# A change to a kernel

A Trainium2 kernel in raw Bass. Each change is traced through the code before it is run; then its result is given, and at the end why.

## The inputs

From the reference program:

~~~python
kernel_name = 'mk_conv_seq_d2_conv_nchw1024_r4_e644af'
~~~

The reference program's inputs, by name, type and shape:

~~~text
x: float32 [4, 256, 16, 16]
L0_conv_w1: float32 [64, 256, 1, 1]
L0_conv_gn1_scale: float32 [64]
L0_conv_gn1_bias: float32 [64]
L0_conv_w_off: float32 [27, 64, 3, 3]
L0_conv_b_off: float32 [27]
L0_conv_w2: float32 [64, 64, 3, 3]
L0_conv_gn2_scale: float32 [64]
L0_conv_gn2_bias: float32 [64]
L0_conv_w3: float32 [256, 64, 1, 1]
L0_conv_gn3_scale: float32 [256]
L0_conv_gn3_bias: float32 [256]
L1_conv_w1: float32 [64, 256, 1, 1]
L1_conv_peg_w: float32 [64, 1, 3, 3]
L1_conv_peg_b: float32 [64]
L1_conv_w2: float32 [64, 64, 3, 3]
L1_conv_w3: float32 [256, 64, 1, 1]
L1_conv_bn1_g: float32 [64]
L1_conv_bn1_b: float32 [64]
L1_conv_bn1_m: float32 [64]
L1_conv_bn1_v: float32 [64]
L1_conv_bn2_g: float32 [64]
L1_conv_bn2_b: float32 [64]
L1_conv_bn2_m: float32 [64]
L1_conv_bn2_v: float32 [64]
L1_conv_bn3_g: float32 [256]
L1_conv_bn3_b: float32 [256]
L1_conv_bn3_m: float32 [256]
L1_conv_bn3_v: float32 [256]
~~~

## The kernel

This version passes the check below. Parts that the changes do not touch are left out, as marked.

~~~python
from contextlib import ExitStack
import concourse.bass as bass
from concourse import mybir
P = 128
B, C, H, W = 4, 256, 16, 16
HALVES = 2
B2 = B // HALVES
N = H * W
CB = 64
TAPS = 9
OFF = 3 * TAPS
OFF_ROWS = 32
CH = C // P
PIX = B2 * N
NQ = N // P
T = B2 * NQ
ROWS_Q = H // NQ
PER_SLOT = 3
SLOT_OF = (1, 2, 0)
TURNS = TAPS // PER_SLOT
TAPS_A = 5
BANK = 512
V_MAIN = BANK // CB
UNITS = T * HALVES
ROOT_AT, NORMALISE_AT = 20, 22
WHOLE = UNITS - HALVES
THIRDS = tuple((i, j) for i in range(WHOLE) for j in range(TURNS)) + tuple(
    (WHOLE + h, j) for j in range(TURNS) for h in range(HALVES))
def third_after(t, k):
    return THIRDS.index((HALVES * t + 1, k // PER_SLOT)) + 1
def products_before(i, j):
    return i + 1 if i < WHOLE else WHOLE + HALVES * j + i - WHOLE + 1
HP, WP = H + 2, W + 2
EPS = 1e-5
QMAX = float(2 ** 15 - 1)
LEAST_MAX = 1e-12
ROUND = 1.5 * 2.0 ** 23
LAST_WHOLE = (1, 1)
SQRT2 = 1.4142135623730951
LEAST_POWER = 2.0 ** -14
# ... lines 41 to 45 left out
ALU = mybir.AluOpType
ACT = mybir.ActivationFunctionType
AX_X = mybir.AxisListType.X
(V_GN1S, V_GN1B, V_GN2S, V_GN2B, V_GN3S, V_GN3B, V_PEGB, V_BOFF, V_BNG, V_BNB, V_BNM, V_BNV) = (
    0, 1, 2, 3, 4, 8, 12, 13, 14, 18, 22, 26)
V_COLS = 30
Q_W1, Q_PEG, Q_W2, Q_W3 = 0, CH * CB, CH * CB + TAPS, CH * CB + TAPS + TAPS * CB
Q_COLS = Q_W3 + C
C_FOLD, C_COORD, C_ID, C_AVG8, C_DEV8 = 0, CB, CB + H, CB + H + P, CB + H + 2 * P
C_COLS = C_DEV8 + P
PIECES = ((0, 0, 0, 2), (1, 0, 0, 2), (0, 1, 0, 2), (1, 1, 0, 2))
IDLE = (7, 2, 3, 4, 8, 5, 1, 7, 7, 5, 0, 6, 0, 6, 0, 2, 0, 3)
def build(nc, x, first, pairs, consts, woff, grid, w2, w3, wq, out):
    with ExitStack() as ctx:
        def sb(name, shape, dt=F32):
            return ctx.enter_context(nc.sbuf_tensor(name, shape, dt))
        def ps(name, shape):
            return ctx.enter_context(nc.psum_tensor(name, shape, F32))
        def sem(name):
            return ctx.enter_context(nc.semaphore(name))
# ... lines 66 to 72 left out
        ident = consts_sb[:, C_ID:C_ID + P]
        avg8 = consts_sb[:, C_AVG8:C_AVG8 + P]
        dev8 = consts_sb[:, C_DEV8:C_DEV8 + P]
        fold = consts_sb[:, C_FOLD:C_FOLD + CB]
        coord = consts_sb[:, C_COORD:C_COORD + H]
# ... lines 78 to 89 left out
        feat_flat = sb("feat_flat", [P, PIX])
        om_sb = sb("om_sb", [P, PIX])
        omt_sb = sb("omt_sb", [P, B2, NQ, HALVES, OFF_ROWS])
        mask = sb("mask", [P, B2, NQ, HALVES, TAPS])
        hats = sb("hats", [P, T, HALVES, 2, TAPS, H])
        g_rows = [sb(f"g_rows{i}", [P, TAPS, H, W]) for i in range(3)]
        g_cols = [[sb(f"g_cols{t}{h}", [P, TAPS * NQ, P]) for h in range(HALVES)] for t in range(T)]
        v_sb = sb("v_sb", [P, B, NQ, TAPS, CB])
        feat2 = sb("feat2", [P, B2, N])
        spent = [g_cols[0][h][:].rearrange("p k n -> p (k n)") for h in range(HALVES)]
        SIZE = CH * PIX * HALVES
        def pieces(t):
            return t.rearrange("p (c b h n) -> p c b h n", c=CH, b=B2, h=HALVES)
        y0 = pieces(spent[0][:, 0:SIZE])
        act = sb("act", [P, B2, N])
        quot, res = (pieces(g_cols[1][h][:].rearrange("p k n -> p (k n)")[:, 0:SIZE]) for h in range(HALVES))
        pads = [sb(f"pad{i}", [P, B2, HALVES, HP, WP], BF16) for i in range(2)]
        raw = sb("raw", [P, B2, N])
        zeros = sb("zeros", [P, BANK], BF16)
        zero_sb = sb("zero_sb", [P, 1])
        one_sb = sb("one_sb", [P, 1])
        minus_round = sb("minus_round", [P, 1])
        eps_sb = sb("eps_sb", [P, 1])
        stats = sb("stats", [P, B2, 4, 6])
        mv = sb("mv", [P, B2, 4, 2])
        var = sb("var", [P, B2, 4])
        dev_sb = sb("dev_sb", [P, B2, 4])
        std = sb("std", [P, B2, 4])
        rstd = sb("rstd", [P, B2, 4])
        gn_scale = sb("gn_scale", [P, B2, 4])
        mean_gamma = sb("mean_gamma", [P, B2, 4])
        gn_bias = sb("gn_bias", [P, B2, 4])
        bn_std = sb("bn_std", [P, 4])
        bn_inv = sb("bn_inv", [P, 4])
        bn_off = sb("bn_off", [P, 4])
        piece_max = sb("piece_max", [P, B2, 4])
        mx = sb("mx", [P, 5, B2])
        unused = sb("unused", [P, B2 * P])
        least_scale = sb("least_scale", [P, 1])
        first_max = sb("first_max", [P, 5])
        first_scale = sb("first_scale", [P, 5])
        q_inv = sb("q_inv", [P, 5])
        q_scale = sb("q_scale", [P, 5])
        q_floor = sb("q_floor", [P, 1])
        bn_minus = sb("bn_minus", [P, 2])
        bn_mul = sb("bn_mul", [P, 4])
        slot = [ps(f"slot{i}", [P, 2 * BANK]) for i in range(3)]
        both_acc = ps("acc", [P, B2 * BANK])
        acc = [both_acc[:, BANK * b2:BANK * b2 + BANK] for b2 in range(B2)]
        small = [slot[2][:, BANK * b2:BANK * b2 + BANK] for b2 in range(B2)]
        first_in, pairs_in, consts_in, woff_in, grid_in, w2_in, w3_in, wq_in, stored = (
            sem(n) for n in ("first_in", "pairs_in", "consts_in", "woff_in", "grid_in", "w2_in", "w3_in", "wq_in", "stored"))
# ... lines 142 to 147 left out
        mv_ready = sem("mv_ready")
        sums_done = sem("sums_done")
        sq_ready = sem("sq_ready")
        sq_done = sem("sq_done")
        var_ready = sem("var_ready")
        std_ready = sem("std_ready")
        gn_ready = sem("gn_ready")
        feat_ready = sem("feat_ready")
# ... lines 156 to 180 left out
        max_ready = sem("max_ready")
        max_spread = sem("max_spread")
        relu_ready = sem("relu_ready")
        quot_ready = sem("quot_ready")
# ... lines 185 to 191 left out
        sum_ready = sem("sum_ready")
        half_ready = sem("half_ready")
        res_ready = sem("res_ready")
        chain = sem("dve_chain")
        block = ctx.enter_context(nc.Block())
        def window(tile, b2, k):
            dy, dx = k // 3, k % 3
            return tile[:, b2, dy:dy + H, dx:dx + W]
        def inner(tile, b2):
            return tile[:, b2, 1:1 + H, 1:1 + W]
        def image(t):
            return t.rearrange("p (y x) -> p y x", y=H)
        def conv3_out(c, h, b2):
            if b2 == 1 and c == 0:
                return acc[h][:, 0:N]
            bank = c * (1 - b2)
            return slot[h][:, BANK * bank:BANK * bank + N]
        def vars_of(b2):
            return acc[0][:, 0:4] if b2 == 0 else slot[1][:, BANK:BANK + 4]
        def sums_of(n, b2):
            return acc[0][:, N:N + 8] if n == 3 else small[b2][:, 0:8]
        SPREADS = (0, 1, 3, 4, 5)
        def spread_of(n, b2):
            return small[b2][:, P:2 * P]
        def last_out(c, b2):
            return ((slot[0], slot[1]), (both_acc, slot[2]))[b2][c][:].rearrange("p (h n) -> p h n", h=HALVES)[:, :, 0:N]
        def rows(h):
            return slice(CB * h, CB * h + CB)
        def flat(t):
            return t.rearrange("p h n -> p (h n)")
        x_v = x.rearrange("(h b) (c p) n -> b c p h n", h=HALVES, c=CH)
        out_v = out.rearrange("(h b) (c p) n -> b c p h n", h=HALVES, c=CH)
        @block.sync
        def _(sp):
            sp.dma_start(first_sb[:], first).then_inc(first_in, 16)
            sp.dma_start(x_sb[:, 1, 0], x_v[0, 1]).then_inc(x_in[0][1], 16)
            sp.dma_start(pairs_sb[:], pairs).then_inc(pairs_in, 16)
            for c in range(CH):
                sp.dma_start(x_sb[:, c, 1], x_v[1, c]).then_inc(x_in[1][c], 16)
            sp.dma_start(woff_sb[:], woff).then_inc(woff_in, 16)
            sp.dma_start(grid_sb[:], grid).then_inc(grid_in, 16)
            sp.dma_start(consts_sb[:], consts).then_inc(consts_in, 16)
            sp.dma_start(w2_sb[:], w2).then_inc(w2_in, 16)
            sp.dma_start(wq_sb[:], wq).then_inc(wq_in, 16)
            sp.dma_start(w3_sb[:], w3).then_inc(w3_in, 16)
            for i, (c, b2, h, n) in enumerate(PIECES):
                sp.wait_ge(res_ready, i + 1)
                if i == len(PIECES) - 1:
                    sp.wait_ge(half_ready, 1)
                sp.dma_start(out_v[b2, c, :, h:h + n], res[:, c, b2, h:h + n]).then_inc(stored, 16)
            sp.wait_ge(stored, 16 * len(PIECES))
        @block.gpsimd
        def _(pool):
            nc.gpsimd.memset(feat[:], 0.0).then_inc(pads_zero, 1)
            for t in pads:
                nc.gpsimd.memset(t[:], 0.0).then_inc(pads_zero, 1)
            for b2 in range(B2):
                pool.wait_ge(feat_ready, b2 + 1)
                nc.gpsimd.tensor_copy(image(feat_flat[:, N * b2:N * b2 + N]), inner(feat, b2)).then_inc(flat_ready, 1)
            pool.wait_ge(wq_ready, 1)
            nc.gpsimd.tensor_tensor(
                pegq[:], fold.unsqueeze(1).to_broadcast([P, TAPS, CB]),
                wqb[:, Q_PEG:Q_PEG + TAPS].unsqueeze(2).to_broadcast([P, TAPS, CB]), ALU.mult).then_inc(placed, 1)
        @block.tensor
        def _(pe):
            def idle(n, bank):
                for _ in range(n):
                    nc.tensor.matmul(bank, zeros[:, 0:P], zeros[:], start=True, stop=True)
            spare = slot[1][:, BANK:2 * BANK]
            pe.wait_ge(zeros_ready, 1)
            idle(IDLE[0], spare)
            def conv1(b2):
                for c in range(CH):
                    pe.wait_ge(x_in[b2][c], 16)
                    for h in range(HALVES):
                        mm = nc.tensor.matmul(acc[b2][rows(h), 0:N], w1_sb[:, c, :], x_sb[:, c, b2, h, :],
                                              start=(c == 0), stop=(c == CH - 1))
                mm.then_inc(conv1_done, 1)
            def pair_sums(n, b2):
                pe.wait_ge(mv_ready, n)
                nc.tensor.matmul(sums_of(n, b2)[:, 0:2], avg2, mv[:, b2, 0, :], start=True, stop=True)
                nc.tensor.matmul(sums_of(n, b2)[:, 4:5], dev2, mv[:, b2, 0, 0:1], start=True, stop=True
                                 ).then_inc(sums_done, 1)
            pe.wait_ge(first_in, 16)
            conv1(0)
            idle(IDLE[1], spare)
            pe.wait_ge(pairs_in, 16)
            pair_sums(1, 0)
            conv1(1)
            idle(IDLE[2], spare)
            pair_sums(2, 1)
            def om_step(b2, s):
                for p in range(2):
                    k = s + TAPS_A * p
                    if k < TAPS:
                        mm = nc.tensor.matmul(slot[0][CB * p:CB * p + CB, BANK * b2:BANK * b2 + N],
                                              woff_sb[:, k, :], window(feat, b2, k), start=(s == 0),
                                              stop=(k in (TAPS_A - 1, TAPS - 1)))
                return mm
            def om_turn(b2):
                pe.wait_ge(om_ready, b2 + 1)
                pe.wait_ge(om_rest_ready, b2 + 1)
                for q in range(NQ):
                    at = N * b2 + P * q
                    mm = nc.tensor.matmul(slot[1][:, BANK * b2 + CB * q:BANK * b2 + CB * q + CB],
                                          om_sb[:, at:at + P], fold, start=True, stop=True)
                mm.then_inc(omt_done, 1)
            pe.wait_ge(woff_in, 16)
            for b2 in range(B2):
                pe.wait_ge(feat_ready, b2 + 1)
                for s in range(TAPS_A):
                    mm = om_step(b2, s)
                    if b2 == 1 and s == 1:
                        pe.wait_ge(consts_in, 16)
                        om_turn(0)
                mm.then_inc(om_done, 1)
            v_banks = [small[0], small[1], acc[0], acc[1]]
            pe.wait_ge(w2_in, 16)
            def make_v(i):
                b2, q, h = i // 4, i // 2 % 2, i % 2
                pe.wait_ge(flat_ready, b2 + 1)
                if i >= 4:
                    pe.wait_ge(v_ready, i - 3)
                at = N * b2 + P * q
                lhs = feat_flat[rows(h), at:at + P]
                nc.tensor.matmul(v_banks[i % 4], lhs, w2_sb[rows(h), 0:BANK], start=True, stop=True
                                 ).then_inc(v_done, 1)
            def make_last_v(i):
                b2, q, h = i // 4, i // 2 % 2, i % 2
                at = BANK * h + CB * (i // 2)
                return nc.tensor.matmul(slot[0][:, at:at + CB], feat_flat[rows(h), N * b2 + P * q:N * b2 + P * q + P],
                                        w2_sb[rows(h), BANK:TAPS * CB], start=True, stop=True)
            for i in range(4):
                make_v(i)
# ... lines 326 to 328 left out
            for i in range(4, 2 * T):
                make_v(i)
                mm = make_last_v(i)
            mm.then_inc(v_done, 1)
            def turn(n):
                i, j = THIRDS[n]
                pe.wait_ge(g_ready, products_before(i, j))
                if n < TURNS:
                    pe.wait_ge(v_ready, (5, 6, 2 * T + 1)[n])
                else:
                    pe.wait_ge(g_copied, n - TURNS + 1)
                for k in range(PER_SLOT * j, PER_SLOT * j + PER_SLOT):
                    for q in range(NQ):
                        at = CB * (NQ * (k - PER_SLOT * j) + q)
                        for r in range(HALVES):
                            mm = nc.tensor.transpose(
                                slot[SLOT_OF[n % TURNS]][:, BANK * r + at:BANK * r + at + CB],
                                g_rows[i % 3][rows(r), k, ROWS_Q * q:ROWS_Q * q + ROWS_Q, :],
                                ident[rows(r), CB * r:CB * r + CB])
                mm.then_inc(turned, 1)
            def sample(t, first_tap, last_tap):
                b2, at = t // NQ, P * (t % NQ)
                for k in range(first_tap, last_tap + 1):
                    pe.wait_ge(g_copied, third_after(t, k))
                    for q in range(NQ):
                        for h in range(HALVES):
                            mm = nc.tensor.matmul(
                                acc[b2][rows(h), at:at + P], v_sb[:, B2 * h + b2, q, k, :],
                                g_cols[t][h][:, NQ * k + q, :],
                                start=(k == 0 and q == 0), stop=(k == TAPS - 1 and q == NQ - 1))
                return mm
            def turns(first, last):
                for n in range(first, last + 1):
                    turn(n)
# ... lines 363 to 374 left out
            turns(18, 20)
            pair_sums(3, 0)
            sample(2, 4, 6)
            turns(21, 23)
            sample(2, 7, 8)
            sample(3, 0, 1)
            def conv3(b2):
                pe.wait_ge(feat2_ready, b2 + 1)
                for c in range(CH):
                    if b2 == 1 and c == 1:
                        pe.wait_ge(norm3_ready, 2)
                    for h in range(HALVES):
                        mm = nc.tensor.matmul(conv3_out(c, h, b2), w3_sb[rows(h), h, P * c:P * c + P],
                                              feat2[rows(h), b2, :], start=True, stop=True)
                    mm.then_inc(conv3_done, 1)
            def eight_means(b2):
                pe.wait_ge(mv_ready, 4 + 2 * b2)
                nc.tensor.matmul(small[b2][:, 8:12], avg8, mv[:, b2, :, 0], start=True, stop=True)
                nc.tensor.matmul(small[b2][:, 12:16], dev8, mv[:, b2, :, 0], start=True, stop=True
                                 ).then_inc(sums_done, 1)
                nc.tensor.matmul(vars_of(b2), avg8, mv[:, b2, :, 1], start=True, stop=False,
                                 skip_group_check=True)
            def eight_vars(b2):
                pe.wait_ge(sq_ready, b2 + 1)
                nc.tensor.matmul(vars_of(b2), avg8, dev_sb[:, b2, :], start=False, stop=True,
                                 skip_group_check=True
                                 ).then_inc(sq_done, 1)
            def spread_max(n, b2=0):
                biased = n >= 3
                if biased:
                    pe.wait_ge(raw_ready, B2 * (n - 2))
                else:
                    pe.wait_ge(max_ready, SPREADS[n] - (n == 2 and b2 == 0))
                nc.tensor.matmul(spread_of(n, b2), mx[:, n, (b2, B2 - 1)[biased]:(b2, B2 - 1)[biased] + 1].to_broadcast([P, P]), ident,
                                 start=not biased, stop=True, is_transpose=not biased,
                                 skip_group_check=True).then_inc(max_spread, 1)
            def spread_bias(n):
                pe.wait_ge(quot_ready, CH * B2 + B2 * (n - 3) + 1)
                nc.tensor.matmul(spread_of(n, 0), bn_off[:, n - 3:n - 2].to_broadcast([P, P]), ident,
                                 start=True, stop=False, skip_group_check=True)
            pe.wait_ge(w3_in, 16)
            pe.wait_ge(g_copied, len(THIRDS))
            conv3(0)
            sample(3, 2, 8).then_inc(sampled, 1)
            eight_means(0)
            pair_sums(5, 1)
            eight_vars(0)
            pe.wait_ge(std_ready, 5)
            idle(IDLE[4], acc[0])
            conv3(1)
            pe.wait_ge(norm3_ready, 3)
            idle(IDLE[5], slot[0][:, BANK:2 * BANK])
            pe.wait_ge(half_read, 1)
            eight_means(1)
            idle(IDLE[6], slot[0][:, BANK:2 * BANK])
            eight_vars(1)
            idle(IDLE[7] + 4, slot[0][:, BANK:2 * BANK])
            spread_max(1)
            idle(IDLE[8], spare)
            for b2 in range(B2):
                for c in range(CH):
                    if (b2, c) == LAST_WHOLE:
                        pe.wait_ge(whole_by_dve, 1)
                    else:
                        pe.wait_ge(whole_by_act, CH * b2 + c + 1)
                    for h in range(HALVES):
                        mm = nc.tensor.matmul(acc[b2][rows(h), 0:N], w1q[:, CB * c:CB * c + CB],
                                              quot[:, c, b2, h, :], start=(c == 0), stop=(c == CH - 1))
                mm.then_inc(qconv_done, 1)
                if b2 == 1:
                    spread_max(2, 0)
                    idle(IDLE[17], spare)
                    spread_max(2, 1)
            idle(IDLE[9], spare)
            def parts_ready(n, b2):
                pe.wait_ge(lo_ready, HALVES * (B2 * (n - 2) + b2 + 1))
                pe.wait_ge(hi_ready, HALVES * (B2 * (n - 2) + b2 + 1))
            def window_conv(weights, pad, n):
                spread_bias(n + 1)
                for b2 in range(B2):
                    parts_ready(n, b2)
                    for k in range(TAPS):
                        for h in range(HALVES):
                            mm = nc.tensor.matmul(acc[b2][rows(h), 0:N], weights(k), window(pad[:, b2], h, k),
                                                  start=(k == 0), stop=(k == TAPS - 1))
                    mm.then_inc(qconv_done, 1)
                spread_max(n + 1)
                idle(IDLE[11 + 2 * (n - 2)], spare)
            pe.wait_ge(placed, 1)
            window_conv(lambda k: pegq[:, k, :], pads[0], 2)
            window_conv(lambda k: wqb[:, Q_W2 + CB * k:Q_W2 + CB * k + CB], pads[1], 3)
            for b2 in range(B2):
                if b2 == 0:
                    pe.wait_ge(whole_by_dve, 2)
                else:
                    pe.wait_ge(whole_by_act, CH * B2)
                for c in range(CH):
                    for h in range(HALVES):
                        mm = nc.tensor.matmul(last_out(c, b2)[:, h, :], w3q[rows(h), P * c:P * c + P],
                                              quot[:, 0, 0].rearrange("p b n -> p (b n)")[rows(h), N * b2:N * b2 + N],
                                              start=True, stop=True)
                    mm.then_inc(qconv_done, 1)
        @block.scalar
        def _(a):
# ... lines 479 to 482 left out
            def root(done, b2):
                a.wait_ge(var_ready, done)
                nc.scalar.activation(std[:, b2, 0:1], var[:, b2, 0:1], ACT.Sqrt, bias=eps_sb[:, 0:1]
                                     ).then_inc(std_ready, 1)
            def normalise(done, b2, dst, src, ready):
                a.wait_ge(gn_ready, 2 * done)
                nc.scalar.activation(dst, src, ACT.Relu, bias=gn_bias[:, b2, 0:1], scale=gn_scale[:, b2, 0:1]
                                     ).then_inc(ready, 1)
            root(1, 0)
            a.wait_ge(pads_zero, 1)
            normalise(1, 0, inner(feat, 0), image(acc[0][:, 0:N]), feat_ready)
            root(2, 1)
            normalise(2, 1, inner(feat, 1), image(acc[1][:, 0:N]), feat_ready)
            def copy_om_rest(b2):
                a.wait_ge(om_done, b2 + 1)
                nc.scalar.activation(om_sb[CB:P, N * b2:N * b2 + N], slot[0][CB:P, BANK * b2:BANK * b2 + N],
                                     ACT.Copy).then_inc(om_rest_ready, 1)
            def make_mask(b2):
                a.wait_ge(omt_ready, b2 + 1)
                nc.scalar.activation(mask[:, b2], omt_sb[:, b2, :, :, 2 * TAPS:OFF], ACT.Sigmoid
                                     ).then_inc(mask_ready, 1)
            def copy_omt(b2):
                a.wait_ge(omt_done, b2 + 1)
                nc.scalar.activation(omt_sb[:, b2].rearrange("p q h o -> p (q h o)"),
                                     slot[1][:, BANK * b2:BANK * b2 + NQ * CB], ACT.Copy).then_inc(omt_ready, 1)
                make_mask(b2)
            def distance(t):
                a.wait_ge(diff_ready, t - 1)
                v = hats[:, t].rearrange("p h a k y -> p (h a k y)")
                nc.scalar.activation(v, v, ACT.Abs).then_inc(abs_ready, 1)
                a.wait_ge(abs_ready, t - 1)
                nc.scalar.activation(v, v, ACT.Relu, bias=one_sb[:, 0:1], scale=-1.0).then_inc(relu1_ready, 1)
            v_banks = [small[0], small[1], acc[0], acc[1]]
            def copy_v(i):
                b2, q, h = i // 4, i // 2 % 2, i % 2
                a.wait_ge(v_done, i + 1)
                nc.scalar.activation(v_sb[:, B2 * h + b2, q, 0:V_MAIN, :].rearrange("p k o -> p (k o)"),
                                     v_banks[i % 4], ACT.Copy).then_inc(v_ready, 1)
# ... lines 521 to 534 left out
            def copy_g(n):
                i, j = THIRDS[n]
                per = PER_SLOT * NQ
                a.wait_ge(turned, n + 1)
                src = slot[SLOT_OF[n % TURNS]][:].rearrange("p (r n) -> p r n", r=HALVES)[:, :, 0:per * CB]
                dst = g_cols[i // HALVES][i % HALVES][:, per * j:per * j + per, :]
                nc.scalar.activation(dst.rearrange("p k (r n) -> p k r n", r=HALVES),
                                     src.rearrange("p r (k n) -> p k r n", k=per), ACT.Copy).then_inc(g_copied, 1)
# ... lines 543 to 556 left out
            def norm3(b2, pieces3=(0, 1, 2)):
                a.wait_ge(gn_ready, 2 * (5 + b2))
                for i in pieces3:
                    c, h = i // HALVES, i % HALVES
                    nc.scalar.activation(y0[:, c, b2, h, :], conv3_out(c, h, b2),
                                         ACT.Identity, bias=gn_bias[:, b2, i:i + 1], scale=gn_scale[:, b2, i:i + 1]
                                         ).then_inc(norm3_ready, 1)
            def relu0(b2):
                a.wait_ge(sum_ready, 4 * b2 + 4)
                nc.scalar.activation(flat(y0[:, 0, b2]), flat(y0[:, 0, b2]), ACT.Relu).then_inc(relu_ready, 1)
            def square4(b2):
                a.wait_ge(sums_done, 4 + 2 * b2)
                nc.scalar.activation(dev_sb[:, b2, :], small[b2][:, 12:16], ACT.Square).then_inc(sq_ready, 1)
            def root4(b2):
                a.wait_ge(sq_done, b2 + 1)
                nc.scalar.activation(std[:, b2, :], vars_of(b2), ACT.Sqrt, bias=eps_sb[:, 0:1]
                                     ).then_inc(std_ready, 1)
            square4(0)
            root(4, 1)
# ... lines 576 to 583 left out
            def high_part(dst, src, done):
                a.wait_ge(quot_ready, done)
                nc.scalar.activation(dst, src, ACT.Copy, scale=256.0).then_inc(hi_ready, 1)
            def byte(t, n, dt):
                return t.bitcast(dt).rearrange("p (n e) -> p n e", e=4)[:, :, n]
# ... lines 589 to 595 left out
            def high_parts(n, dst):
                for b2 in range(B2):
                    for h in range(HALVES):
                        src = byte(q2[rows(h), N * b2:N * b2 + N], 1, I8)
                        high_part(dst(b2, h), image(src), CH * B2 + B2 * (n - 2) + b2 + 1)
# ... lines 601 to 617 left out
        def _(dve):
            count = [0]
            def settle(ins):
                count[0] += 1
                ins.then_inc(chain, 1)
                dve.wait_ge(chain, count[0])
            def before_next(ins):
                count[0] += 1
                ins.then_inc(chain, 1)
            tt, ts, stt = nc.vector.tensor_tensor, nc.vector.tensor_scalar, nc.vector.scalar_tensor_tensor
            nc.vector.memset(zeros[:], 0.0).then_inc(zeros_ready, 1)
            nc.vector.memset(eps_sb[:], EPS)
            nc.vector.memset(zero_sb[:], 0.0)
# ... lines 631 to 633 left out
            dve.wait_ge(first_in, 16)
            ts(bn_std[:], vec[:, V_BNV:V_BNV + 4], EPS, None, ALU.add).then_inc(bn_var_ready, 1)
            def moments(b2):
                settle(nc.vector.bn_stats(stats[:, b2, 0, :], acc[b2][:, 0:N]))
                nc.vector.bn_aggr(mv[:, b2, 0, :], stats[:, b2, 0, :]).then_inc(mv_ready, 1)
            def pair_var(done, b2):
                dve.wait_ge(sums_done, done)
                sums = sums_of(done, b2)
                ts(var[:, b2, 0:1], sums[:, 4:5], sums[:, 4:5], sums[:, 1:2], ALU.mult, ALU.add
                   ).then_inc(var_ready, 1)
            def pair_scale(done, b2, gamma, beta):
                before_next(tt(mean_gamma[:, b2, 0:1], sums_of(done, b2)[:, 0:1], vec[:, gamma:gamma + 1], ALU.mult))
                dve.wait_ge(std_ready, min(done, 4))
                settle(nc.vector.reciprocal(rstd[:, b2, 0:1], std[:, b2, 0:1]))
                tt(gn_scale[:, b2, 0:1], rstd[:, b2, 0:1], vec[:, gamma:gamma + 1], ALU.mult).then_inc(gn_ready, 1)
                stt(gn_bias[:, b2, 0:1], mean_gamma[:, b2, 0:1], rstd[:, b2, 0:1], vec[:, beta:beta + 1], ALU.mult,
                    ALU.subtract, reverse1=True).then_inc(gn_ready, 1)
            dve.wait_ge(conv1_done, 1)
            moments(0)
# ... lines 653 to 658 left out
            def add_grid(b2):
                dve.wait_ge(om_done, b2 + 1)
                stt(om_sb[0:CB, N * b2:N * b2 + N], slot[0][0:CB, BANK * b2:BANK * b2 + N],
                    vec[0:CB, V_BOFF:V_BOFF + 1], grid_sb[:, N * b2:N * b2 + N], ALU.add, ALU.add
                    ).then_inc(om_ready, 1)
            def differences(t):
                dve.wait_ge(omt_ready, t // NQ + 1)
                return tt(hats[:, t].rearrange("p h a k y -> p h (a k) y"),
                          omt_sb[:, t // NQ, t % NQ, :, 0:2 * TAPS].unsqueeze(3).to_broadcast(
                              [P, HALVES, 2 * TAPS, H]),
                          coord.unsqueeze(1).unsqueeze(1).to_broadcast([P, HALVES, 2 * TAPS, H]), ALU.subtract)
            def make_hats(t):
                v = hats[:, t].rearrange("p h a k y -> p (h a k y)")
                settle(ts(v.bitcast(I32), v.bitcast(I32), 0x7FFFFFFF, None, ALU.bitwise_and))
                ts(v, v, 1.0, 1.0, ALU.min, ALU.subtract).then_inc(hats_made, 1)
            def apply_mask(t):
                if t < NQ:
                    dve.wait_ge(hats_made, t + 1)
                else:
                    dve.wait_ge(relu1_ready, t - 1)
                dve.wait_ge(mask_ready, t // NQ + 1)
                tt(hats[:, t, :, 1], hats[:, t, :, 1],
                   mask[:, t // NQ, t % NQ].unsqueeze(3).to_broadcast([P, HALVES, TAPS, H]), ALU.mult
                   ).then_inc(hats_ready, 1)
            def make_g(i, first_tap=0, last_tap=TAPS - 1):
                t, h = i // HALVES, i % HALVES
                taps = slice(first_tap, last_tap + 1)
                shape = [P, last_tap + 1 - first_tap, H, W]
                dve.wait_ge(hats_ready, t + 1)
                if i >= 3:
                    dve.wait_ge(turned, TURNS * (i - 2))
                tt(g_rows[i % 3][:, taps], hats[:, t, h, 1, taps].unsqueeze(3).to_broadcast(shape),
                   hats[:, t, h, 0, taps].unsqueeze(2).to_broadcast(shape), ALU.mult).then_inc(g_ready, 1)
            dve.wait_ge(grid_in, 16)
            dve.wait_ge(consts_in, 16)
            add_grid(0)
            dve.wait_ge(bn_std_ready, 1)
            settle(nc.vector.reciprocal(bn_std[:], bn_std[:]))
            settle(tt(bn_inv[:], bn_std[:], vec[:, V_BNG:V_BNG + 4], ALU.mult))
            settle(tt(bn_off[:], bn_inv[:], vec[:, V_BNM:V_BNM + 4], ALU.mult))
            settle(tt(bn_off[:], vec[:, V_BNB:V_BNB + 4], bn_off[:], ALU.subtract))
            settle(stt(bn_off[:, 0:1], bn_inv[:, 0:1], vec[:, V_PEGB:V_PEGB + 1], bn_off[:, 0:1], ALU.mult, ALU.add))
            settle(ts(bn_minus[:], bn_off[:, 0:2], -1.0, None, ALU.mult))
            dve.wait_ge(omt_done, 1)
            nc.vector.tensor_copy(omt_sb[:, 0].rearrange("p q h o -> p (q h o)"), slot[1][:, 0:NQ * CB]
                                  ).then_inc(omt_ready, 1)
            settle(differences(0))
            make_hats(0)
            add_grid(1)
            apply_mask(0)
            make_g(0)
            make_g(1)
            settle(differences(1))
            make_hats(1)
            apply_mask(1)
# ... lines 714 to 721 left out
            def make_third(j, h):
                make_g(WHOLE + h, PER_SLOT * j, PER_SLOT * j + PER_SLOT - 1)
# ... lines 724 to 730 left out
            dve.wait_ge(wq_in, 16)
            settle(ts(wq_mag[:].bitcast(I32), wq_sb[:].bitcast(I32), 0x7FFFFFFF, None, ALU.bitwise_and))
            settle(ts(wq_mag[:], wq_mag[:], SQRT2, 1e-20 * SQRT2, ALU.mult, ALU.add))
            pair_var(3, 0)
            make_third(2, 1)
            pair_scale(3, 0, V_GN2S, V_GN2B)
            settle(ts(wq_mag[:].bitcast(I32), wq_mag[:].bitcast(I32), 0x7F800000, None, ALU.bitwise_and))
            settle(ts(wq_mag[:], wq_mag[:], LEAST_POWER, 1.0, ALU.max, ALU.min))
            dve.wait_ge(sign_ready, 1)
            tt(wqb[:], wq_mag[:], wq_sign[:], ALU.mult).then_inc(wq_ready, 1)
            tt(w1q[:], wq_mag[:, Q_W1:Q_W1 + CH * CB], wq_sign[:, Q_W1:Q_W1 + CH * CB], ALU.mult).then_inc(wq_ready, 1)
            def eight_moments(b2):
                for c in range(CH):
                    dve.wait_ge(conv3_done, CH * b2 + c + 1)
                    for h in range(HALVES):
                        last = nc.vector.bn_stats(stats[:, b2, HALVES * c + h, :],
                                                  conv3_out(c, h, b2))
                    settle(last)
                    for i in range(HALVES * c, HALVES * c + HALVES):
                        last = nc.vector.bn_aggr(mv[:, b2, i, :], stats[:, b2, i, :])
                last.then_inc(mv_ready, 1)
            def eight_scale(b2):
                dve.wait_ge(sq_ready, b2 + 1)
                before_next(tt(mean_gamma[:, b2, :], small[b2][:, 8:12], vec[:, V_GN3S:V_GN3S + CH * HALVES],
                               ALU.mult))
                dve.wait_ge(std_ready, 5 + b2)
                settle(nc.vector.reciprocal(rstd[:, b2, :], std[:, b2, :]))
                tt(gn_scale[:, b2, :], rstd[:, b2, :], vec[:, V_GN3S:V_GN3S + CH * HALVES], ALU.mult
                   ).then_inc(gn_ready, 1)
                settle(tt(dev_sb[:, b2, :], rstd[:, b2, :], mean_gamma[:, b2, :], ALU.mult))
                tt(gn_bias[:, b2, :], vec[:, V_GN3B:V_GN3B + CH * HALVES], dev_sb[:, b2, :], ALU.subtract
                   ).then_inc(gn_ready, 1)
            def norm3(b2):
                dve.wait_ge(gn_ready, 2 * (5 + b2))
                ts(y0[:, 1, b2, 1, :], conv3_out(1, 1, b2), gn_scale[:, b2, 3:4],
                   gn_bias[:, b2, 3:4], ALU.mult, ALU.add).then_inc(half_read, 1)
            def add_residual(b2, order):
                for i, normed in order:
                    c, h = i // HALVES, i % HALVES
                    if normed:
                        dve.wait_ge(norm3_ready, 3 * b2 + normed)
                    else:
                        dve.wait_ge(half_read, b2 + 1)
                    last = nc.vector.tensor_tensor_reduce(y0[:, c, b2, h, :], y0[:, c, b2, h, :], x_sb[:, c, b2, h, :],
                                                          1.0, 0.0, ALU.add, ALU.max, piece_max[:, b2, i:i + 1])
                    last.then_inc(sum_ready, 1)
            def largest(b2):
                dve.wait_ge(sum_ready, 4 * b2 + 4)
                if b2 == B2 - 1:
                    nc.vector.tensor_reduce(mx[:, 1, 0:1], piece_max[:].rearrange("p b i -> p (b i)"), AX_X, ALU.max
                                            ).then_inc(max_ready, 1)
                return ts(flat(y0[:, 1, b2]), flat(y0[:, 1, b2]), 0.0, None, ALU.max)
            def first_half_max(n, floor):
                dve.wait_ge(max_spread, SPREADS[n] - 1)
                settle(nc.vector.tensor_reduce(first_max[:, n:n + 1], spread_of(n, 0), AX_X, ALU.max))
                settle(ts(first_scale[:, n:n + 1], first_max[:, n:n + 1], floor, 1.0 / QMAX, ALU.max, ALU.mult))
            def make_scale(n, floor):
                dve.wait_ge(max_spread, SPREADS[n])
                settle(nc.vector.tensor_tensor_reduce(unused[:, 0:P], spread_of(n, n == 2),
                                                      zero_sb[:].to_broadcast([P, P]), 1.0 / QMAX,
                                                      floor, ALU.add, ALU.max,
                                                      q_scale[:, n:n + 1]))
                settle(nc.vector.reciprocal(q_inv[:, n:n + 1], q_scale[:, n:n + 1]))
            eight_moments(0)
            dve.wait_ge(sampled, 2)
            moments(1)
            pair_var(5, 1)
            pair_scale(5, 1, V_GN2S, V_GN2B)
            eight_scale(0)
            norm3(0)
            eight_moments(1)
            add_residual(0, ((3, 0), (0, 1), (1, 2), (2, 3)))
            largest(0)
            eight_scale(1)
            norm3(1)
            add_residual(1, ((3, 0), (0, 1), (1, 2), (2, 3)))
            last = largest(1)
            settle(last)
            make_scale(1, least_scale[:, 0:1])
            def quotient(n, dst, src):
                ts(dst, src, q_inv[:, n:n + 1], ROUND, ALU.mult, ALU.add).then_inc(quot_ready, 1)
            def byte(t, n, dt):
                return t.bitcast(dt).rearrange("p (n e) -> p n e", e=4)[:, :, n]
            def low_part(dst, src, done):
                dve.wait_ge(quot_ready, done)
                nc.vector.tensor_copy(dst, src).then_inc(lo_ready, 1)
            for i in range(B2 * CH):
                b2, c = i // CH, i % CH
# ... lines 819 to 822 left out
            last_q = flat(quot[:, CH - 1, B2 - 1])
            ts(last_q, last_q, ROUND, None, ALU.subtract).then_inc(whole_by_dve, 1)
            q2 = quot[:, 0, 0].rearrange("p b n -> p (b n)")
            def parts(n, srcs, dst):
                if n > 2:
                    done = HALVES * B2 * (n - 2)
                    dve.wait_ge(hi_ready, done)
                    dve.wait_ge(lo_ready, done)
                def quotients(b2):
                    if n > 2:
                        dve.wait_ge(act_ready, B2 * (n - 3) + b2 + 1)
                    quotient(n, q2[:, N * b2:N * b2 + N], srcs[b2])
                def low_parts(b2):
                    for h in range(HALVES):
                        low = byte(q2[rows(h), N * b2:N * b2 + N], 0, U8)
                        low_part(dst(b2, h), image(low), CH * B2 + B2 * (n - 2) + b2 + 1)
                quotients(0)
                if n == 4:
                    dve.wait_ge(quot_ready, CH * B2 + 2 * B2 + 1)
                    ts(q2[:, 0:N], q2[:, 0:N], ROUND, None, ALU.subtract).then_inc(whole_by_dve, 1)
                    quotients(1)
                    before_next(ts(bn_mul[:, 2:4], bn_inv[:, 2:4], q_scale[:, 4:5], None, ALU.mult))
                else:
                    low_parts(0)
                    quotients(1)
                    low_parts(1)
            for b2 in range(B2):
                dve.wait_ge(qconv_done, b2 + 1)
                nc.vector.tensor_reduce(mx[:, 2, b2:b2 + 1], acc[b2][:, 0:N], AX_X, ALU.max,
                                        apply_absolute_value=True).then_inc(max_ready, 1)
                if b2 == 0:
                    settle(ts(q_floor[:], q_inv[:, 1:2], LEAST_MAX, None, ALU.mult))
            first_half_max(2, q_floor[:, 0:1])
            make_scale(2, first_scale[:, 2:3])
            parts(2, [acc[b2][:, 0:N] for b2 in range(B2)], lambda b2, h: inner(pads[0][0:CB, b2], h))
            settle(tt(q_scale[:, 2:3], q_scale[:, 2:3], q_scale[:, 1:2], ALU.mult))
            settle(tt(bn_mul[:, 0:1], q_scale[:, 2:3], bn_inv[:, 0:1], ALU.mult))
            for n in (3, 4):
                for b2 in range(B2):
                    dve.wait_ge(qconv_done, B2 * (n - 2) + b2 + 1)
                    if n == 4:
                        dve.wait_ge(act_ready, b2 + 1)
                    top = mx[:, n, b2:b2 + 1]
                    least = mx[:, n, b2 - 1:b2] if b2 > 0 else bn_minus[:, n - 3:n - 2]
                    if b2 > 0:
                        dve.wait_ge(raw_ready, B2 * (n - 3) + b2)
                    nc.vector.tensor_tensor_reduce(raw[:, b2, :], acc[b2][:, 0:N],
                                                   bn_mul[:, n - 3:n - 2].to_broadcast([P, N]), 1.0,
                                                   least, ALU.mult, ALU.max, top
                                                   ).then_inc(raw_ready, 1)
                make_scale(n, least_scale[:, 0:1])
                parts(n, [act[:, b2, :] for b2 in range(B2)],
                      (lambda b2, h: inner(pads[1][0:CB, b2], h)))
                if n == 3:
                    settle(tt(bn_mul[:, 1:2], q_scale[:, 3:4], bn_inv[:, 1:2], ALU.mult))
                    tt(w3q[:], wq_mag[:, Q_W3:Q_W3 + C], wq_sign[:, Q_W3:Q_W3 + C], ALU.mult).then_inc(wq_ready, 1)
            dve.wait_ge(chain, count[0])
            for i, (c, b2, h, n) in enumerate(PIECES):
                dve.wait_ge(qconv_done, 3 * B2 + i + 1)
                stt(res[:, c, b2], last_out(c, b2), bn_mul[:, 2 + c:3 + c],
                    y0[:, c, b2], ALU.mult, ALU.add).then_inc(sum_ready, 1)
            dve.wait_ge(sum_ready, 4 * B2 + len(PIECES))
            ts(res[:, c, b2, 1, :], res[:, c, b2, 1, :], bn_off[:, 2 + c:3 + c], 0.0, ALU.add, ALU.max
               ).then_inc(half_ready, 1)
def kernel(**inputs):
# ... lines 888 to 891 left out
    a = {k: np.asarray(v) for k, v in inputs.items()}
    first = np.zeros((P, CH * CB + V_COLS), f)
    first[:, 0:CH * CB] = a["L0_conv_w1"][:, :, 0, 0].reshape(CB, CH, P).transpose(2, 1, 0).reshape(P, CH * CB)
    vec = first[:, CH * CB:]
    def both(col, v):
        vec[:CB, col] = v
        vec[CB:, col] = v
# ... lines 899 to 905 left out
    for col, p in ((V_BNG, "g"), (V_BNB, "b"), (V_BNM, "m"), (V_BNV, "v")):
        both(col, a["L1_conv_bn1_" + p])
        both(col + 1, a["L1_conv_bn2_" + p])
        vec[:, col + 2:col + 4] = a["L1_conv_bn3_" + p].reshape(CH, P).T
    consts = np.zeros((P, C_COLS), f)
    eye = np.eye(P, dtype=f)
    consts[:, C_ID:C_ID + P] = eye
    pairs = np.zeros((P, 2 * P), f)
    for g, t, at_avg, at_dev in ((2, pairs, 0, P), (8, consts, C_AVG8, C_DEV8)):
        mean = np.kron(np.eye(P // g, dtype=f), np.full((g, g), 1.0 / g, f))
# ... lines 916 to 919 left out
    consts[:, C_COORD:C_COORD + H] = np.arange(H, dtype=f)
    woff = np.zeros((HALVES, CB, TAPS, HALVES, OFF_ROWS), f)
    for h in range(HALVES):
        woff[h, :, :, h, 0:OFF] = a["L0_conv_w_off"].reshape(OFF, CB, TAPS).transpose(1, 2, 0)
    grid = np.zeros((HALVES, OFF_ROWS, B2, H, W), f)
    for k in range(TAPS):
        grid[:, k] = np.arange(W, dtype=f) + (k % 3 - 1)
        grid[:, TAPS + k] = (np.arange(H, dtype=f) + (k // 3 - 1))[:, None]
    w2 = np.zeros((HALVES, CB, TAPS * CB), f)
    w2[:] = a["L0_conv_w2"].reshape(CB, CB, TAPS).transpose(1, 2, 0).reshape(CB, TAPS * CB)
# ... lines 930 to 944 left out
    args = [nc.dram_tensor(k, v.shape, F32, kind="ExternalInput").ap() for k, v in arrays.items()]
    out = nc.dram_tensor("out", (B, C, N), F32, kind="ExternalOutput").ap()
# ... lines 947 to 950 left out
~~~

## The check

Each version is built for the chip and then run in the instruction-level simulator with its race detector on. The run must end, and the outputs must be finite and agree with the reference within bounds. A version can fail by a data race, a semaphore race, a deadlock, NaN or inf, wrong values, a read of memory that it has not written, or a refusal by the build. The simulator fills memory that was never written with NaN and refuses most reads of bytes that still belong to an earlier tile. The race detector takes semaphore waits and drains, with what follows from them, as order. Queue order serves between TensorE's matmuls and transposes, except in the row-tile case below; on another engine it does not order a compute instruction's write after an earlier compute instruction's read, whatever the distance. It also counts as data races, when nothing orders them, two engines on one PSUM bank and 32-partition quadrant, reads included; two matmuls from different row tiles of one tiling mode into one bank and quadrant; and two Pool instructions in which different Q7 cores both read or both write the same 16 partitions, the cores being counted from each operand's start partition. A wait on an engine's compute instruction covers its earlier compute instructions. Most reads of SBUF or PSUM bytes last written under another tensor's name are refused, padding included.

## Change 1, to the kernel above

~~~diff
--- before.py
+++ after.py
@@ -207,12 +207,12 @@
             bank = c * (1 - b2)
             return slot[h][:, BANK * bank:BANK * bank + N]
         def vars_of(b2):
-            return acc[0][:, 0:4] if b2 == 0 else slot[1][:, BANK:BANK + 4]
+            return small[0][:, 16:20] if b2 == 0 else slot[1][:, BANK:BANK + 4]
         def sums_of(n, b2):
             return acc[0][:, N:N + 8] if n == 3 else small[b2][:, 0:8]
         SPREADS = (0, 1, 3, 4, 5)
         def spread_of(n, b2):
-            return small[b2][:, P:2 * P]
+            return small[0][:, P + P * b2:2 * P + P * b2]
         def last_out(c, b2):
             return ((slot[0], slot[1]), (both_acc, slot[2]))[b2][c][:].rearrange("p (h n) -> p h n", h=HALVES)[:, :, 0:N]
         def rows(h):
@@ -418,9 +418,9 @@
             sample(3, 2, 8).then_inc(sampled, 1)
             eight_means(0)
             pair_sums(5, 1)
+            idle(2, acc[0])
             eight_vars(0)
-            pe.wait_ge(std_ready, 5)
-            idle(IDLE[4], acc[0])
+            idle(6, acc[0])
             conv3(1)
             pe.wait_ge(norm3_ready, 3)
             idle(IDLE[5], slot[0][:, BANK:2 * BANK])
@@ -443,7 +443,7 @@
                 mm.then_inc(qconv_done, 1)
                 if b2 == 1:
                     spread_max(2, 0)
-                    idle(IDLE[17], spare)
+                    idle(1, spare)
                     spread_max(2, 1)
             idle(IDLE[9], spare)
             def parts_ready(n, b2):
@@ -750,7 +750,10 @@
                         last = nc.vector.bn_aggr(mv[:, b2, i, :], stats[:, b2, i, :])
                 last.then_inc(mv_ready, 1)
             def eight_scale(b2):
-                dve.wait_ge(sq_ready, b2 + 1)
+                if b2 == 0:
+                    dve.wait_ge(std_ready, 5)
+                else:
+                    dve.wait_ge(sq_ready, b2 + 1)
                 before_next(tt(mean_gamma[:, b2, :], small[b2][:, 8:12], vec[:, V_GN3S:V_GN3S + CH * HALVES],
                                ALU.mult))
                 dve.wait_ge(std_ready, 5 + b2)
@@ -780,14 +783,11 @@
                     nc.vector.tensor_reduce(mx[:, 1, 0:1], piece_max[:].rearrange("p b i -> p (b i)"), AX_X, ALU.max
                                             ).then_inc(max_ready, 1)
                 return ts(flat(y0[:, 1, b2]), flat(y0[:, 1, b2]), 0.0, None, ALU.max)
-            def first_half_max(n, floor):
-                dve.wait_ge(max_spread, SPREADS[n] - 1)
-                settle(nc.vector.tensor_reduce(first_max[:, n:n + 1], spread_of(n, 0), AX_X, ALU.max))
-                settle(ts(first_scale[:, n:n + 1], first_max[:, n:n + 1], floor, 1.0 / QMAX, ALU.max, ALU.mult))
             def make_scale(n, floor):
                 dve.wait_ge(max_spread, SPREADS[n])
-                settle(nc.vector.tensor_tensor_reduce(unused[:, 0:P], spread_of(n, n == 2),
-                                                      zero_sb[:].to_broadcast([P, P]), 1.0 / QMAX,
+                cols = B2 * P if n == 2 else P
+                settle(nc.vector.tensor_tensor_reduce(unused[:, 0:cols], small[0][:, P:P + cols],
+                                                      zero_sb[:].to_broadcast([P, cols]), 1.0 / QMAX,
                                                       floor, ALU.add, ALU.max,
                                                       q_scale[:, n:n + 1]))
                 settle(nc.vector.reciprocal(q_inv[:, n:n + 1], q_scale[:, n:n + 1]))
@@ -851,9 +851,8 @@
                 nc.vector.tensor_reduce(mx[:, 2, b2:b2 + 1], acc[b2][:, 0:N], AX_X, ALU.max,
                                         apply_absolute_value=True).then_inc(max_ready, 1)
                 if b2 == 0:
-                    settle(ts(q_floor[:], q_inv[:, 1:2], LEAST_MAX, None, ALU.mult))
-            first_half_max(2, q_floor[:, 0:1])
-            make_scale(2, first_scale[:, 2:3])
+                    settle(ts(q_floor[:], q_inv[:, 1:2], LEAST_MAX / QMAX, None, ALU.mult))
+            make_scale(2, q_floor[:, 0:1])
             parts(2, [acc[b2][:, 0:N] for b2 in range(B2)], lambda b2, h: inner(pads[0][0:CB, b2], h))
             settle(tt(q_scale[:, 2:3], q_scale[:, 2:3], q_scale[:, 1:2], ALU.mult))
             settle(tt(bn_mul[:, 0:1], q_scale[:, 2:3], bn_inv[:, 0:1], ALU.mult))
~~~

### Trace

1. The hunks in order.
- `vars_of(0)` moves from `acc[0][:, 0:4]` to `small[0][:, 16:20]`; `spread_of` moves both halves into `small[0]`, columns 128:256 and 256:384.
- TensorE: `idle(2, acc[0])` before `eight_vars(0)`, `idle(6, acc[0])` after it; `pe.wait_ge(std_ready, 5)` is removed.
- `idle(1, spare)` replaces `idle(IDLE[17], spare)`.
- `eight_scale(0)` waits on `std_ready` 5 instead of `sq_ready` 1.
- `first_half_max` is removed; `make_scale(2)` reads 256 columns of `small[0]` into `unused[:, 0:256]`.
- `q_floor` takes the factor 1/QMAX and becomes the floor of `make_scale(2)`.

2. Banks. `small[b2]` is bank b2 of `slot[2]`, `acc[b2]` is bank b2 of `both_acc`, and `spare` is bank 1 of `slot[1]`. `conv3_out(c, h, 0)` is `slot[h]` bank c. `conv3_out(0, h, 1)` is `acc[h]`, and `conv3_out(1, h, 1)` is `slot[h]` bank 0.

3. The variance group in `small[0]`. `eight_means(0)` issues three matmuls: columns 8:12, then columns 12:16 with `then_inc(sums_done, 1)`, which makes `sums_done` 4, then `vars_of(0)` with `start=True, stop=False` and no increment. Does another `start=True` fall into this bank before `eight_vars(0)` accumulates? Between them lie `pair_sums(5, 1)`, which writes `small[1]`, and `idle(2, acc[0])`, which writes another tensor. The third matmul clears the bits of the bank, sets columns 16:20 and leaves the data in 8:16 in place. The accumulation is therefore correct.

4. ScalarE against the third matmul. `square4(0)` runs `a.wait_ge(sums_done, 4 + 2 * b2)`, that is 4, and then reads `small[0][:, 12:16]` on all 128 partitions. That wait covers the second matmul and those before it. The third matmul is issued after the increment and now writes `small[0][:, 16:20]`, the same bank, on all four quadrants (`avg8` has 128 columns).
- Is the read ordered after the third matmul? The next TensorE increment is `sums_done` 5 in `pair_sums(5, 1)`. ScalarE learns of it through `root(4, 1)`, which waits on `var_ready` from `pair_var(5, 1)`. That call is printed after `square4(0)`.
- Could an earlier ScalarE wait cover it? Lines 543 to 556 are left out, and they are not guessed at. `norm3`, `relu0` and `root4` are only definitions at this point.
- Is the third matmul ordered after the read? Its only wait is `mv_ready` 4, taken before all three. TensorE waits on `sq_ready` 1 only in `eight_vars(0)`, later.

In the passing code this matmul went to `acc[0]`, away from the bank that `square4(0)` reads. The Trainium skill, "PSUM — Partial Sum Buffer", states that two engines on one bank and quadrant collide even at disjoint columns, and that PSUM is to be guarded by bank rather than by address. The printed lines leave a TensorE write and a ScalarE read of `slot[2]` bank 0 unordered. The check counts that as a data race, and it does not depend on timing.

5. The b2 = 1 counterpart. `vars_of(1)` stays in `slot[1]` bank 1, while `square4(1)` reads `small[1]`. These are different banks, so the fault of step 4 belongs to b2 = 0 alone.

6. Later users of `small[0]` in this phase.
- `eight_vars(0)` waits on `sq_ready` 1, which `square4(0)` increments, so that write follows the read.
- `root4(0)` waits on `sq_done` 1 before it reads columns 16:20.
- `eight_scale(0)` reads columns 8:12 on VectorE. `std_ready` counts `root` 1, 2, 3 and `root(4, 1)` as 4 (`min(done, 4)` in `pair_scale`), so 5 is `root4(0)`. The new wait puts the VectorE read after both the TensorE write and the ScalarE read.
- The dropped `sq_ready` 1 wait is implied by the chain `square4(0)`, `eight_vars(0)`, `sq_done` 1, `root4(0)`. The rewrite of `dev_sb[:, 0]` stays behind the matmul that read it.

7. The new idles into `acc[0]`, and the removed `std_ready` 5 wait. Who last read `acc[0]`?
- `moments(0)` of the second pass feeds `mv_ready` 3, which TensorE awaits in `pair_sums(3, 0)`.
- `pair_var(3, 0)` and `pair_scale(3, 0)` read `acc[0][:, 256:264]`. They precede `eight_moments(0)` on VectorE, whose `mv_ready` 4 TensorE awaits in `eight_means(0)`.
- ScalarE's normalise into `feat2` b2 = 0 is covered by `feat2_ready` 1 in `conv3(0)`.

Both idles follow all three waits. The removed wait guarded the read of `acc[0][:, 0:4]` by `root4(0)`, and that read has left the bank. `conv3(1)` then overwrites `acc[0]` and `acc[1]` behind `feat2_ready` 2. That increment sits behind `gn_ready` from `pair_scale(5, 1)`, and so behind `moments(1)`. Its c = 1 part keeps the `norm3_ready` 2 wait, which follows `gn_ready` 10 and `eight_moments(0)`.

One question stays smaller. The h = 0 matmul of `conv3(1)` uses 64 rows and follows full-height idles in the same bank. The check names row tiles of one tiling mode, and these are different modes, so queue order serves.

8. The spreads.
- `spread_max(1)` writes columns 128:256 of `small[0]` as before.
- `spread_max(2, 0)` waits on `max_ready` 2 and writes the same columns. That increment follows the settled `make_scale(1)` on VectorE.
- `spread_max(2, 1)` waits on `max_ready` 3 and now writes columns 256:384. Its `start=True` clears bits only, so columns 128:256 keep their data.
- `make_scale(2)` waits on `max_spread` 3, which covers both transposes. Removing `first_half_max` removes the one read that fell between them, together with its `max_spread` 2 wait.
- `unused` is `[P, B2 * P]`, 256 columns, and the operation has one PSUM tensor input.
- `spread_bias(3)` waits on `quot_ready` 5, which follows `make_scale(2)`.

For n = 1, 3 and 4, `small[0][:, 128:256]` equals the old `spread_of(n, False)`.

9. Values. The old scale was the maximum of half 1 over QMAX and `first_scale`, which is max(half 0, floor) over QMAX. The new scale is the maximum over both halves over QMAX, seeded with floor over QMAX. These agree up to rounding. `q_floor` is written and settled at b2 = 0, before its use. `first_max` and `first_scale` are now unused in the printed code.

10. Weighing. Steps 3 and 5 to 9 close on waits or on arithmetic. Step 4 stays open: the third matmul of `eight_means(0)` writes `slot[2]` bank 0 after the `sums_done` increment that releases `square4(0)` to read that bank, and no printed wait orders the two. No deadlock arises, since the `std_ready` 5 wait on VectorE already existed two statements further down. The forecast is a PSUM bank conflict reported as a data race.

Verdict before the run: it fails with a data race (chance of passing: 6 in 100).

### Result

The version failed with a data race.

~~~text
PsumBankConflict: PSUM bank conflict (core 0): Activation READ(slot2) and the earlier PE WRITE(slot2) both use PSUM bank 4, partitions 0-31, and nothing orders them: the earlier instruction is PE instruction #503 and engine Activation is only synchronized with PE instructions through #502.
Prior Instruction I-707 :  PE Matmult out=[dt.float32@slot2_set+16:[[1024, 128], [1, 4]]] in=[dt.float32@mv_set+1:[[16, 128], [2, 4]], dt.float32@consts_sb_set+208:[[464, 128], [1, 128]]] start_tensor_calc=True stop_tensor_calc=False tile_size=(128, 128) tile_position=(0, 0) 
Current Instruction I-1003 : ACT Activation wait:S[sums_done]>=4 out=[dt.float32@dev_sb_set:[[8, 128], [1, 4]]] in=[dt.float32@slot2_set+12:[[1024, 128], [1, 4]], 0, 1, 0] func=ActivationFunctionType.Square  update:S[sq_ready]++1
~~~

## Trying a fix

Step 4 found this: I-707 (PE #503) is the third matmul of `eight_means(0)`, columns 16:20; I-1003 is `square4(0)` reading columns 12:16. `sums_done` 4 covers only #502. The increment belongs on the third matmul; issuing that one first would let the later starts clear its bits.

~~~diff
--- before.py
+++ after.py
@@ -391,8 +391,7 @@
                 pe.wait_ge(mv_ready, 4 + 2 * b2)
                 nc.tensor.matmul(small[b2][:, 8:12], avg8, mv[:, b2, :, 0], start=True, stop=True)
-                nc.tensor.matmul(small[b2][:, 12:16], dev8, mv[:, b2, :, 0], start=True, stop=True
-                                 ).then_inc(sums_done, 1)
+                nc.tensor.matmul(small[b2][:, 12:16], dev8, mv[:, b2, :, 0], start=True, stop=True)
                 nc.tensor.matmul(vars_of(b2), avg8, mv[:, b2, :, 1], start=True, stop=False,
-                                 skip_group_check=True)
+                                 skip_group_check=True).then_inc(sums_done, 1)
             def eight_vars(b2):
                 pe.wait_ge(sq_ready, b2 + 1)
~~~

The `sums_done` 4 wait then covers all three writes to `small[0]`, and `eight_vars(0)` already waits for the read through `sq_ready` 1. Each call still increments once, so no count shifts, and the third matmul waits for nothing new, so no deadlock arises. For b2 = 1 the increment only moves behind one more matmul. The remaining risk is a second fault, in the moved spreads or idles or in left-out lines, which the first one hid. Chance of passing: 88 in 100.

The patched version passed the check.

The pass confirms that moving the increment orders `square4(0)` after all three matmuls of `eight_means(0)`, and that no second fault hid behind it in the check; the patched version was not run on a chip. The patch cures the fault and keeps all of the change. For b2 = 1 it also holds `square4(1)` behind a matmul into `slot[1]` bank 1 that it need not await, which gives up a possible overlap.

## Why change 1 failed

The rule that decides the case is in the check: two engines on one PSUM bank and 32-partition quadrant must be ordered, reads included. The Trainium skill, "PSUM — Partial Sum Buffer", agrees. Before the change the variance matmul wrote `acc[0]`, another bank, so an increment one matmul earlier released nothing that collided.

On a chip the skill page states that an overlap raises `PSUM_COLLISION` and can give wrong reads; whether these two short accesses overlap in time is not run.

The trace in hindsight. Step 4 decided it. The message settles that step's doubt over left-out ScalarE lines: no earlier wait reaches the third matmul. Step 6 counted a third `root` that is not printed, and step 7 rested on the unprinted second-pass `moments(0)` and normalise into `feat2`. The patched version leaves the idles, the spreads and `q_floor` as the change made them, and its pass supports steps 7 to 9 in the simulator only, including step 7's reading of tiling modes.

To carry over. When a matmul output moves into a PSUM bank that another engine reads, check that each matmul into the same bank and quadrant is ordered against the read, even where the columns are disjoint. Either the increment that releases the reader covers the matmul, as it now covers the third one of `eight_means(0)`, or the matmul comes after a wait for the read, as in `eight_vars(0)`.
